# A change to a kernel

A Trainium2 kernel in raw Bass. Each change is traced through the code before it is run; then its result is given, and at the end why.

## The inputs

From the reference program:

~~~python
kernel_name = 'mk_adaln_ffn_d2_seqx_r4_25aa64'
~~~

The reference program's inputs, by name, type and shape:

~~~text
x: float32 [32, 64, 1024]
itok_B_0_15: int32 [32]
L0_cond_weight: float32 [16, 1024, 1024]
L0_ffn_W_base: float32 [1024, 1024]
L0_ffn_b_base: float32 [1024]
L0_ffn_W_router: float32 [8, 1024]
L0_ffn_lora_A: float32 [8, 16, 1024]
L0_ffn_lora_B: float32 [8, 1024, 16]
L1_cond_weights: float32 [16, 64, 64]
L1_ffn_up: float32 [16, 64, 256]
L1_ffn_down: float32 [16, 256, 64]
L1_ffn_perm: int32 [1024]
~~~

## The kernel

This version passes the check below. Parts that the changes do not touch are left out, as marked.

~~~python
from contextlib import ExitStack
import concourse.bass as bass
from concourse import mybir
F32 = mybir.dt.float32
F32R = mybir.dt.float32r
I32 = mybir.dt.int32
ALU = mybir.AluOpType
ACT = mybir.ActivationFunctionType
AX_X = mybir.AxisListType.X
P = 128
SEQS, TOK, D = 32, 64, 1024
IDS = 16
EXPERTS, RANK = 8, 16
HEADS, HD, HIDDEN = 16, 64, 256
ER = EXPERTS * RANK
AR = ER + EXPERTS
KT = D // P
SQ = 32
PAIRS = SEQS // 2
GSEQ = 8
GP = GSEQ // 2
GROUPS = SEQS // GSEQ
GT = GSEQ * TOK
STEPS = KT
LAST = GROUPS * STEPS
XBUF = 4
HALF = D // 2
BIG = -3.0e38
SEQ_BITS = 5
CS = KT // 2
SPLIT_ORDER = (0, 1, 4, 2, 3, 5, 6, 7)
GATHERS = range(PAIRS // 4, PAIRS // 4 + KT)
def build(nc, xT, x_seq, ids, adapters, w_base, b_base, lora_a_router, lora_b, mix, up, down, perm, out):
    ctx = ExitStack()
    with ctx:
        def sem(name):
            return ctx.enter_context(nc.semaphore(name))
        start = (nc.sbuf_base + P - 1) // P * P
        used = [0]
        def region(kib):
            used[0] += int(kib * 1024)
            return start + used[0] - int(kib * 1024)
        def at(offset, name, shape, dt=F32):
            return nc.alloc_sbuf_tensor_at(name, shape, dt, offset=offset)
        weights_at = region(64)
# ... lines 46 to 50 left out
        split_at = region(32)
        base_rows = at(split_at, "base_rows", [P, KT, KT, P])
        c_hi = at(split_at, "c_hi", [P, KT, GT], F32R)
        b_hi = at(split_at + 4 * 4096, "b_hi", [P, KT, P], F32R)
        hw_hi = at(split_at + 5 * 4096, "hw_hi", [P, GT], F32R)
        x_in_at = region(8)
        x_in = at(x_in_at, "x_in", [P, 2, 2, KT, TOK])
        up_raw = at(x_in_at, "up_raw", [P, HIDDEN])
        up_hi = at(x_in_at + 2048, "up_hi", [P, HIDDEN], F32R)
        up_lo = at(x_in_at + 4096, "up_lo", [P, HIDDEN], F32R)
        down_sb = at(x_in_at + 6144, "down_sb", [P, 2, 2, 2, HD])
# ... lines 62 to 75 left out
        act_sb = at(c_tok_at, "act_sb", [P, 4, GT])
        ar_at = region(4.25)
        ar_sb = at(ar_at, "ar_sb", [P, KT, AR])
        y_hi = at(ar_at, "y_hi", [P, GT], F32R)
        y_lo = at(ar_at + 2048, "y_lo", [P, GT], F32R)
        hw_at, b_at = region(8), region(4)
        hw_t = at(hw_at, "hw_t", [P, SEQS * TOK])
        hw_lo = at(hw_at, "hw_lo", [P, SEQS * TOK], F32R)
        b_rows = at(b_at, "b_rows", [P, KT, ER])
        b_lo = at(b_at, "b_lo", [P, KT, P], F32R)
        xres = at(region(8), "xres", [P, XBUF, GT])
        x1_tok = at(region(2), "x1_tok", [P, GT])
        mix_at = region(4)
        mix_sb = at(mix_at, "mix_sb", [P, 2, GP, HD])
        mix_now = at(mix_at + 2048, "mix_now", [P, GP, HD])
# ... lines 91 to 96 left out
        row_in = at(region(0.03125), "row_in", [P, KT], I32)
        row_out = at(region(0.03125), "row_out", [P, KT], I32)
# ... lines 99 to 105 left out
        wide = [ctx.enter_context(nc.psum_tensor(f"wide{i}", [P, 2, GT], F32)) for i in range(2)]
        bank4 = ctx.enter_context(nc.psum_tensor("bank4", [P, GT], F32))
        y_wide = ctx.enter_context(nc.psum_tensor("y_wide", [P, 2, GT], F32))
        bank7 = ctx.enter_context(nc.psum_tensor("bank7", [P, GT], F32))
        banks = [wide[i // 2][:, i % 2, :] for i in range(4)] + \
# ... lines 111 to 115 left out
        sorted_ps = banks[7]
        u_ps, c_ps, d_ps = banks[0:4], banks[4], banks[7]
        y_ps = y_wide[:, :, 0:GT // 2].rearrange("f z (p t) -> f p z t", t=TOK)
        second_ps, tr_ps, last_hw_ps = banks[7], banks[5], banks[5]
        ids_in, sort_ids_in, perm_in, ar_in, b_in, bias_in, mix_in, up_in = (
            sem(n) for n in ("ids_in", "sort_ids_in", "perm_in", "ar_in", "b_in", "bias_in", "mix_in", "up_in"))
        base_in = [sem(f"base_in{j}") for j in range(KT)]
        x_in_in = [sem(f"x_in_in{i}") for i in range(2)]
        slot_in = [[sem(f"slot_in{z}_{k}") for k in range(KT)] for z in range(2)]
        xres_in = [sem(f"xres_in{i}") for i in range(XBUF)]
        stored = [sem(f"stored{i}") for i in range(XBUF)]
        down_in = [sem(f"down_in{i}") for i in range(2)]
        waited = sem("waited")
        mix_ready, mix_begun = sem("mix_ready"), sem("mix_begun")
        ident_ok, consts, number_ok, sorting, placed_ok, sorted_done, order_ok = (
            sem(n) for n in ("ident_ok", "consts", "number_ok", "sorting", "placed_ok", "sorted_done", "order_ok"))
        loads_ok = sem("loads_ok")
        rows_ok, row_in_step, row_out_step = (sem(n) for n in ("rows_ok", "row_in_step", "row_out_step"))
        b_tr, b_hi_ok, b_ok, base_tr, base_turned, base_hi_ok, base_ok = (
            sem(n) for n in ("b_tr", "b_hi_ok", "b_ok", "base_tr", "base_turned", "base_hi_ok", "base_ok"))
# ... lines 136 to 139 left out
        part_used, c_hi_ok, c_lo_ok, hw_hi_ok, hw_lo_ok, up_hi_ok, up_ok = (
            sem(n) for n in ("part_used", "c_hi_ok", "c_lo_ok", "hw_hi_ok", "hw_lo_ok", "up_hi_ok", "up_ok"))
        c_done, x1_ok, tr_done, x1_tok_ok, y_done, y_hi_ok, y_ok = (
            sem(n) for n in ("c_done", "x1_ok", "tr_done", "x1_tok_ok", "y_done", "y_hi_ok", "y_ok"))
        u_done, act_ok, d_done, fin_ok = (sem(n) for n in ("u_done", "act_ok", "d_done", "fin_ok"))
        x_rows = xT.rearrange("d (g t) -> (d g) t", t=GT)
        out_rows = out.rearrange("d (g t) -> (d g) t", t=GT)
        bias_rows = b_base.rearrange("(d a) -> d a", a=1)
        def over_steps(eng, step, first=2):
            for j in range(first):
                step(0, j)
            with eng.Fori(0, GROUPS - 1) as g:
                for j in range(first, STEPS + first):
                    step(g + j // STEPS, j % STEPS)
            for j in range(first, STEPS):
                step(GROUPS - 1, j)
        def last_seqs(eng):
            return [eng.value_load(order[0:1, 2, (z + 1) * PAIRS - 1:(z + 1) * PAIRS], min_val=0, max_val=SEQS - 1)
                    for z in range(2)]
        def c_bank(g, j):
            return second_ps if early(g, j, 2) and j == 1 else c_ps
        def early(g, j, n):
            return isinstance(g, int) and g * STEPS + j < n
        block = ctx.enter_context(nc.Block(no_gpsimd_drain=True))
        @block.sync
        def _(sp):
            sp.dma_start(perm_sb[:, :], perm).then_inc(perm_in, 16)
# ... lines 167 to 169 left out
            def of_order(row, t, z, most):
                return sp.value_load(order[0:1, row, bass.ds(t + z * PAIRS, 1)], min_val=0, max_val=most)
# ... lines 172 to 174 left out
                def rows(z, k):
                    sp.dma_start(ring[:, k, z, :], adapters[bass.ds(which[z], 1), k * P:(k + 1) * P, :]
                                 .rearrange("a p o -> p (a o)")).then_inc(slot_in[z][k], 16)
                def rows_of(lists):
                    for k in range(KT):
                        if changed is not None:
                            sp.wait_ge(block_done, (t - 1) * KT + k + 1)
                        for z in lists:
                            rows(z, k)
# ... lines 184 to 199 left out
            def load_up(j):
                for head in range(2):
                    sp.dma_start(up_raw[head * HD:(head + 1) * HD, :],
                                 up[:, (2 * j + head) * HIDDEN:(2 * j + head + 1) * HIDDEN]).then_inc(up_in, 16)
            def load_down(j):
                sp.dma_start(down_sb[:, j % 2, :, :, :], down[:, 2 * j:2 * j + 2, :, :]).then_inc(down_in[j % 2], 16)
            def load_mix(g, p):
                which = [sp.value_load(ids_sb[0:1, bass.ds(g * GSEQ + 2 * p + z, 1)], min_val=0, max_val=IDS - 1)
                         for z in range(2)]
                for z in range(2):
                    sp.dma_start(mix_sb[z * TOK:(z + 1) * TOK, bass.ds(g % 2, 1), p, :],
                                 mix[bass.ds(which[z], 1), :, :].rearrange("a c d -> c a d")).then_inc(mix_in, 16)
# ... lines 212 to 218 left out
            def step(g, j):
                g1, j1 = g + (j + 1) // STEPS, (j + 1) % STEPS
                sp.wait_ge(up_ok, g * STEPS + j + 1)
                load_up(j1)
                if 2 <= j < 2 + GP and not (isinstance(g, int) and g == GROUPS - 1):
                    if j == 2:
                        sp.wait_ge(mix_ready, g + 1)
                    load_mix(g + 1, j - 2)
                sp.wait_ge(d_done, g * STEPS + j)
                load_down(j1)
# ... lines 229 to 236 left out
        def _(pool):
            def on_its_own():
                pool.sem_inc(waited, 1)
            def gather(dst, table, rows, signal):
                pool.indirect_dma_start(dst, None, table, bass.IndirectOffsetOnAxis(ap=rows, axis=0)) \
                    .then_inc(signal, 16)
            def next_row(rows, stepped, j, n):
                pool.tensor_scalar(rows[:, j:j + 1], rows[:, j:j + 1], 1, None, ALU.add).then_inc(stepped, 1)
                pool.wait_ge(stepped, n + 1)
                on_its_own()
# ... lines 247 to 261 left out
            def keep_pair(t):
                seqs = [pool.value_load(order[0:1, 2, bass.ds(t + z * PAIRS, 1)], min_val=0, max_val=SEQS - 1)
                        for z in range(2)]
                pool.wait_ge(c_pair_ok, t * 2 + 2)
                on_its_own()
                for z in range(2):
                    pool.tensor_copy(c_all[:, :, bass.ds(seqs[z] * TOK, TOK)], c_pair[:, :, z * TOK:(z + 1) * TOK]) \
                        .then_inc(c_kept, 1)
            pool.wait_ge(order_ok, 1)
            for t in range(PAIRS - 1):
                keep_pair(t)
                if t in GATHERS:
                    j = t - GATHERS[0]
                    gather(b_rows[:, j, :], lora_b, perm_sb[:, j:j + 1], b_in)
                    gather(bias[:, j:j + 1], bias_rows, perm_sb[:, j:j + 1], bias_in)
            pool.wait_ge(rows_ok, 2)
            for s in range(XBUF):
                next_row(row_in, row_in_step, s, s)
                gather(xres[:, s, :], x_rows, row_in[:, s:s + 1], xres_in[s])
            def store(g, j):
                next_row(row_out, row_out_step, j, g * STEPS + j)
                pool.wait_ge(fin_ok, g * STEPS + j + 1)
                on_its_own()
                pool.indirect_dma_start(out_rows, bass.IndirectOffsetOnAxis(ap=row_out[:, j:j + 1], axis=0),
                                        xres[:, j % XBUF, :], None).then_inc(stored[j % XBUF], 16)
            def refill(g, j):
                b, nj = j % XBUF, (j + XBUF) % STEPS
                next_row(row_in, row_in_step, nj, g * STEPS + j + XBUF)
                pool.wait_ge(stored[b], (g * (STEPS // XBUF) + j // XBUF + 1) * 16)
                on_its_own()
                gather(xres[:, b, :], x_rows, row_in[:, nj:nj + 1], xres_in[b])
            with pool.Fori(0, GROUPS - 1) as g:
                for j in range(STEPS):
                    store(g, j)
                    refill(g, j)
            for j in range(STEPS):
                store(GROUPS - 1, j)
                if j < STEPS - XBUF:
                    refill(GROUPS - 1, j)
            for b in range(XBUF):
                pool.wait_ge(stored[b], GROUPS * (STEPS // XBUF) * 16)
        @block.tensor
        def _(pe):
            def transposes(dst, srcs, signal):
                for i, src in enumerate(srcs):
                    last = pe.transpose(dst[i // 4][:, (i % 4) * P:(i % 4 + 1) * P], src, ident[:, :])
                last.then_inc(signal, 1)
            def landings(t):
                return [pe.value_load(order[0:1, 4, bass.ds(t + z * PAIRS, 1)], min_val=16, max_val=16 * PAIRS)
                        for z in range(2)]
# ... lines 312 to 323 left out
            def turn(t):
                pe.wait_ge(c_tok_ok, 2)
                transposes(turn_ps, [c_tok[:, k * P:(k + 1) * P] for k in range(KT)], turn_done)
            def router(t):
                pe.wait_ge(c_pair_ok, t * 2 + 2)
                for k in range(KT):
                    for z in range(2):
                        toks = slice(z * TOK, (z + 1) * TOK)
                        last = pe.matmul(router_ps[toks, 0:AR], c_pair[:, k, toks], ar_sb[:, k, :],
                                         start=(k == 0), stop=(k == KT - 1), skip_group_check=True)
                last.then_inc(router_done, 1)
            def turn_hw(t):
                pe.wait_ge(hw_ok, t + 1)
                for z in range(2):
                    half = slice(z * ER // 2, (z + 1) * ER // 2)
                    last = pe.matmul(hw_ps[half, 0:P], hw[:, half], ident[:, :], start=True, stop=True,
                                     skip_group_check=True)
                last.then_inc(hw_tr_done, 1)
            def turn_base(j):
                pe.wait_ge(base_in[j], 16)
                if j >= 2:
                    pe.wait_ge(base_turned, j - 1)
                transposes(base_ps[j % 2], [base_rows[:, j, k, :] for k in range(KT)], base_tr)
            def pair(i, half):
                t = i * 2 + half
                landed = landings(t)
                adapter_blocks(i, half, range(0, 5), landed)
                turn_hw(t - 2)
                router(t - 1)
                adapter_blocks(i, half, range(5, 8), landed)
# ... lines 354 to 392 left out
            def base_lows(g, j, part):
                if j == 0:
                    pe.wait_ge(c_lo_ok, g * CS + part + 1)
                for k in range(part * KT // CS, (part + 1) * KT // CS):
                    last = pe.matmul(c_bank(g, j)[:, :], base_t[:, j, 0, k, :], c_lo[:, k, bass.ds(g * GT, GT)],
                                     start=False, stop=False)
                if j == STEPS - 1:
                    last.then_inc(part_used, 1)
            def base(g, j, part):
                base_leads(g, j, part)
                base_lows(g, j, part)
            def lora(g, j):
                if j == 0:
                    pe.wait_ge(hw_hi_ok, g + 1)
                pe.matmul(c_bank(g, j)[:, :], b_hi[:, j, :], hw_hi[:, :], start=False, stop=False)
                pe.matmul(c_bank(g, j)[:, :], b_lo[:, j, :], hw_hi[:, :], start=False, stop=False)
                if j == 0:
                    pe.wait_ge(hw_lo_ok, g + 1)
                pe.matmul(c_bank(g, j)[:, :], b_hi[:, j, :], hw_lo[:, bass.ds(g * GT, GT)],
                          start=False, stop=True).then_inc(c_done, 1)
            def to_tokens(j):
                transposes([tr_ps], [xres[:, j % XBUF, p * P:(p + 1) * P] for p in range(GP)], tr_done)
            def mix_tokens(g, j):
                pe.wait_ge(x1_tok_ok, g * STEPS + j + 1)
                if j == 0:
                    pe.wait_ge(mix_ready, g + 1)
                pe.sem_inc(mix_begun, 1)
                for p in range(GP):
                    for z in range(2):
                        for h in range(2):
                            last = pe.matmul(y_wide[h * HD:(h + 1) * HD, z, p * TOK:(p + 1) * TOK],
                                             x1_tok[z * TOK:(z + 1) * TOK, p * P + h * HD:p * P + (h + 1) * HD],
                                             mix_now[z * TOK:(z + 1) * TOK, p, :], start=True, stop=True,
                                             skip_group_check=True)
                last.then_inc(y_done, 1)
            def up_heads(g, j):
                pe.wait_ge(up_ok, g * STEPS + j + 1)
                pe.wait_ge(y_hi_ok, g * STEPS + j + 1)
                for n, (w, y) in enumerate(((up_hi, y_hi), (up_lo, y_hi), (up_hi, y_lo))):
                    if n == 2:
                        pe.wait_ge(y_ok, g * STEPS + j + 1)
                    for m in range(2):
                        for head in range(2):
                            rows = slice(head * HD, (head + 1) * HD)
                            last = pe.matmul(u_ps[2 * m + head][:, :], w[rows, m * P:(m + 1) * P], y[rows, :],
                                             start=(n == 0), stop=(n == 2))
                        if n == 2:
                            last.then_inc(u_done, 1)
            def down_heads(g, j):
                pe.wait_ge(down_in[j % 2], (g * (STEPS // 2) + j // 2 + 1) * 16)
                pe.wait_ge(fin_ok, g * STEPS + j)
                for m in range(2):
                    pe.wait_ge(act_ok, (g * STEPS + j) * 4 + 2 * m + 2)
                    for head in range(2):
                        last = pe.matmul(d_ps[head * HD:(head + 1) * HD, :], down_sb[:, j % 2, head, m, :],
                                         act_sb[:, 2 * m + head, :], start=(m == 0), stop=(m == 1),
                                         skip_group_check=True)
                last.then_inc(d_done, 1)
            def first_step():
                pe.wait_ge(base_ok, 1)
                for part in range(CS):
                    base_leads(0, 0, part)
                pe.wait_ge(base_ok, 2)
                pe.wait_ge(hw_t_ok, (PAIRS - 1) * 2)
                base_leads(0, 1, 0)
                base_leads(0, 1, 1)
                pe.wait_ge(hw_ok, PAIRS)
                pe.transpose(last_hw_ps[:, 0:P], hw[:, :], ident[:, :]).then_inc(hw_tr_done, 1)
                base_leads(0, 1, 2)
                base_leads(0, 1, 3)
                for part in range(CS):
                    base_lows(0, 0, part)
                    base_lows(0, 1, part)
                pe.wait_ge(b_ok, 1)
                lora(0, 0)
            def second_step():
                lora(0, 1)
                pe.wait_ge(x1_ok, 1)
                to_tokens(0)
                base(0, 2, 0)
                mix_tokens(0, 0)
                base(0, 2, 1)
                up_heads(0, 0)
            def third_step():
                base(0, 2, 2)
                base(0, 2, 3)
                lora(0, 2)
                mix_tokens(0, 1)
                pe.wait_ge(x1_ok, 2)
                down_heads(0, 0)
                up_heads(0, 1)
            def step(g, j):
                if early(g, j, 1):
                    first_step()
                    return
                if early(g, j, 2):
                    second_step()
                    return
                if early(g, j, 3):
                    third_step()
                    return
                if early(g, j, 6) and j == 5:
                    pe.wait_ge(base_ok, KT)
                g1, j1 = (g, j - 1) if j >= 1 else (g - 1, STEPS - 1)
                g2, j2 = (g, j - 2) if j >= 2 else (g - 1, STEPS + j - 2)
                for part in range(CS):
                    base(g, j, part)
                lora(g, j)
                mix_tokens(g1, j1)
                down_heads(g2, j2)
                up_heads(g1, j1)
            over_steps(pe, step, 6)
            pe.wait_ge(x1_ok, LAST)
            to_tokens(STEPS - 1)
            mix_tokens(GROUPS - 1, STEPS - 1)
            down_heads(GROUPS - 1, STEPS - 2)
            up_heads(GROUPS - 1, STEPS - 1)
            down_heads(GROUPS - 1, STEPS - 1)
        @block.scalar
        def _(act):
            act.dma_start(all_ids[:, :], ids.rearrange("(a s) -> a s", a=1).broadcast_to([SEQS, SEQS])) \
                .then_inc(sort_ids_in, 16)
            act.dma_start(ar_sb[:, :, :], lora_a_router.rearrange("(k p) e -> p k e", p=P)).then_inc(ar_in, 16)
            def out_of_acc(t, half):
                act.wait_ge(block_done, (t + 1) * KT)
                nc.scalar.copy(c_tok[:, 0:HALF], acc[half][0][:, :]).then_inc(c_tok_ok, 1)
            def turned(t):
                act.wait_ge(turn_done, 1)
                act.wait_ge(c_kept, t * 2 + 2)
                nc.scalar.copy(c_pair[:, 0:KT // 2, :], turn_ps[0][:, :].rearrange("p (k t) -> p k t", t=P)) \
                    .then_inc(c_pair_ok, 1)
            def keep_last(half, seqs):
                for z in range(2):
                    nc.scalar.copy(c_all[:, half * KT // 2:(half + 1) * KT // 2, bass.ds(seqs[z] * TOK, TOK)],
                                   turn_ps[half][:, :].rearrange("p (k z t) -> p k z t", z=2, t=TOK)[:, :, z, :]) \
                        .then_inc(last_kept, 1)
            def tanh(t):
                act.wait_ge(gap_ok, t + 1)
                nc.scalar.activation(th, gap, ACT.Tanh, scale=0.5).then_inc(tanh_ok, 1)
            def base_leading(j):
                act.wait_ge(block_done, (PAIRS - 1) * KT + j + 1)
                nc.scalar.copy(base_t[:, j, 0, :, :], base_rows[:, j, :, :]).then_inc(base_hi_ok, 1)
            def load_x(t, half):
                for z in range(2):
                    seq = act.value_load(order[0:1, 2, bass.ds(t + z * PAIRS, 1)], min_val=0, max_val=SEQS - 1)
                    act.dma_start(x_in[:, half, z, :, :],
                                  x_seq[bass.ds(seq, 1), :, :, :].rearrange("a p k t -> p (a k) t")) \
                        .then_inc(x_in_in[half], 16)
            def next_x(t, half):
                act.wait_ge(block_done, (t + 1) * KT)
                load_x(t + 2, half)
# ... lines 544 to 573 left out
            keep_last(0, seqs)
            def c_leading(g, part):
                ks = slice(part * KT // CS, (part + 1) * KT // CS)
                if not (isinstance(g, int) and g == 0):
                    act.wait_ge(part_used, (g - 1) * CS + part + 1)
                nc.scalar.copy(c_hi[:, ks, :], c_all[:, ks, bass.ds(g * GT, GT)]).then_inc(c_hi_ok, 1)
            def hw_leading(g):
                nc.scalar.copy(hw_hi[:, :], hw_t[:, bass.ds(g * GT, GT)]).then_inc(hw_hi_ok, 1)
            def gelu(g, j, i):
                act.wait_ge(u_done, (g * STEPS + j) * 2 + i // 2 + 1)
                nc.scalar.activation(act_sb[:, i, :], u_ps[i][:, :], ACT.Gelu).then_inc(act_ok, 1)
            def x1_tokens(way):
                act.wait_ge(tr_done, way + 1)
                nc.scalar.copy(x1_tok[:, :], tr_ps[:, :]).then_inc(x1_tok_ok, 1)
            def up_leading(g, j):
                act.wait_ge(up_in, (g * STEPS + j) * 32 + 32)
                nc.scalar.copy(up_hi[:, :], up_raw[:, :]).then_inc(up_hi_ok, 1)
            def y_leading(g, j):
                act.wait_ge(y_done, g * STEPS + j + 1)
                nc.scalar.copy(y_hi[:, :].rearrange("f (p z t) -> f p z t", z=2, t=TOK), y_ps).then_inc(y_hi_ok, 1)
            def mix_here(g):
                act.wait_ge(mix_in, (g + 1) * (GSEQ * 16))
                nc.scalar.copy(mix_now[:, :, :], mix_sb[:, bass.ds(g % 2, 1), :, :].rearrange("c a p d -> c (a p) d")) \
                    .then_inc(mix_ready, 1)
            def step(g, j):
                g1, j1 = (g, j - 1) if j >= 1 else (g - 1, STEPS - 1)
                if early(g, j, 1):
                    act.wait_ge(base_ok, 5)
                    act.wait_ge(c_kept, PAIRS * 2)
                    act.wait_ge(last_kept, 4)
                    for part in range(CS):
                        c_leading(g, part)
                    tanh(PAIRS - 1)
                    base_leading(7)
                    up_leading(g, j)
                    act.wait_ge(base_ok, 6)
                    act.wait_ge(hw_t_ok, PAIRS * 2)
                    hw_leading(g)
                    mix_here(g)
                    return
                if j == 0:
                    act.wait_ge(c_done, g * STEPS)
                    hw_leading(g)
                splits = j == STEPS - 1 and not (isinstance(g, int) and g == GROUPS - 1)
                if early(g, j, 2):
                    x1_tokens(0)
                if splits:
                    for part in range(CS):
                        c_leading(g + 1, part)
                y_leading(g1, j1)
                if j == 0:
                    mix_here(g)
                ends = isinstance(g, int) and g == GROUPS - 1 and j == STEPS - 1
                gelu(g1, j1, 0)
                gelu(g1, j1, 1)
                if ends:
                    x1_tokens(1)
                    up_leading(g, j)
                gelu(g1, j1, 2)
                gelu(g1, j1, 3)
                if not ends:
                    up_leading(g, j)
            over_steps(act, step)
            y_leading(GROUPS - 1, STEPS - 1)
            for i in range(4):
                gelu(GROUPS - 1, STEPS - 1, i)
        @block.vector
        def _(dve):
            LINKS = 13
            n_sort = [0]
            def sorted_by(ins):
                n_sort[0] += 1
                ins.then_inc(sorting, 1)
                dve.wait_ge(sorting, n_sort[0])
# ... lines 648 to 680 left out
            def out_of_acc(t, half):
                dve.wait_ge(block_done, (t + 1) * KT)
                nc.vector.tensor_copy(c_tok[:, HALF:D], acc[half][1][:, :]).then_inc(c_tok_ok, 1)
# ... lines 684 to 693 left out
            def turned(t):
                dve.wait_ge(turn_done, 1)
                dve.wait_ge(c_kept, t * 2 + 2)
                nc.vector.tensor_copy(c_pair[:, KT // 2:KT, :],
                                      turn_ps[1][:, :].rearrange("p (k t) -> p k t", t=P)) \
                    .then_inc(c_pair_ok, 1)
            def route(t):
                n = [0]
                def link(ins):
                    n[0] += 1
                    ins.then_inc(chain, 1)
                    dve.wait_ge(chain, t * LINKS + n[0])
# ... lines 706 to 732 left out
            def hw_turned(t, hw_ps=hw_ps):
                seqs = [dve.value_load(order[0:1, 2, bass.ds(t + z * PAIRS, 1)], min_val=0, max_val=SEQS - 1)
                        for z in range(2)]
                dve.wait_ge(hw_tr_done, t + 1)
                for z in range(2):
                    nc.vector.tensor_copy(hw_t[:, bass.ds(seqs[z] * TOK, TOK)], hw_ps[:, z * TOK:(z + 1) * TOK]) \
                        .then_inc(hw_t_ok, 1)
            def keep_last(half, seqs):
                for z in range(2):
                    nc.vector.tensor_copy(c_all[:, half * KT // 2:(half + 1) * KT // 2, bass.ds(seqs[z] * TOK, TOK)],
                                          turn_ps[half][:, :].rearrange("p (k z t) -> p k z t", z=2, t=TOK)[:, :, z, :]) \
                        .then_inc(last_kept, 1)
            def base_rest(j):
                dve.wait_ge(base_hi_ok, j + 1)
                nc.vector.tensor_tensor(base_t[:, j, 1, :, :], base_rows[:, j, :, :],
                                        base_t[:, j, 0, :, :].bitcast(F32), ALU.subtract).then_inc(base_ok, 1)
            def pair(t, half):
                turn_pair(t, half)
                hw_turned(t - 1)
                route(t)
# ... lines 753 to 771 left out
            for h in range(2):
                ks = slice(h * KT // 2, (h + 1) * KT // 2)
                last = nc.vector.tensor_tensor(b_lo[:, ks, :], b_ps[h][:, :].rearrange("p (j o) -> p j o", o=P),
                                               b_hi[:, ks, :].bitcast(F32), ALU.subtract)
            last.then_inc(b_ok, 1)
            dve.wait_ge(bias_in, KT * 16)
            def c_rest(g, part):
                ks = slice(part * KT // CS, (part + 1) * KT // CS)
                dve.wait_ge(c_hi_ok, g * CS + part + 1)
                nc.vector.tensor_tensor(c_lo[:, ks, bass.ds(g * GT, GT)], c_all[:, ks, bass.ds(g * GT, GT)],
                                        c_hi[:, ks, :].bitcast(F32), ALU.subtract).then_inc(c_lo_ok, 1)
            def hw_rest(g):
                dve.wait_ge(hw_hi_ok, g + 1)
                nc.vector.tensor_tensor(hw_lo[:, bass.ds(g * GT, GT)], hw_t[:, bass.ds(g * GT, GT)],
                                        hw_hi[:, :].bitcast(F32), ALU.subtract).then_inc(hw_lo_ok, 1)
            def layer0_out(g, j):
                b = j % XBUF
                dve.wait_ge(c_done, g * STEPS + j + 1)
                dve.wait_ge(xres_in[b], (g * (STEPS // XBUF) + j // XBUF + 1) * 16)
                nc.vector.scalar_tensor_tensor(out=xres[:, b, :], in0=c_bank(g, j)[:, :], scalar=bias[:, j:j + 1],
                                               in1=xres[:, b, :], op0=ALU.add, op1=ALU.add).then_inc(x1_ok, 1)
            def up_rest(g, j):
                dve.wait_ge(up_hi_ok, g * STEPS + j + 1)
                nc.vector.tensor_tensor(up_lo[:, :], up_raw[:, :], up_hi[:, :].bitcast(F32),
                                        ALU.subtract).then_inc(up_ok, 1)
            def y_rest(g, j):
                dve.wait_ge(y_hi_ok, g * STEPS + j + 1)
                nc.vector.tensor_tensor(y_lo[:, :].rearrange("f (p z t) -> f p z t", z=2, t=TOK), y_ps,
                                        y_hi[:, :].bitcast(F32).rearrange("f (p z t) -> f p z t", z=2, t=TOK),
                                        ALU.subtract).then_inc(y_ok, 1)
            def result(g, j):
                b = j % XBUF
                dve.wait_ge(d_done, g * STEPS + j + 1)
                nc.vector.tensor_tensor(xres[:, b, :], d_ps[:, :], xres[:, b, :], ALU.add).then_inc(fin_ok, 1)
            def x1_turned(g, j):
                b = j % XBUF
                dve.wait_ge(x1_ok, g * STEPS + j + 1)
                for q in range(P // SQ):
                    for f in range(P // SQ):
                        last = nc.vector.transpose(
                            x1_tok[q * SQ:(q + 1) * SQ, :].rearrange("p (c f) -> p c f", f=P)[:, :, f * SQ:(f + 1) * SQ],
                            xres[f * SQ:(f + 1) * SQ, b, :].rearrange("p (c q t) -> p c q t", c=GP, t=SQ)[:, :, q, :])
                last.then_inc(x1_tok_ok, 1)
            def step(g, j):
                g1, j1 = (g, j - 1) if j >= 1 else (g - 1, STEPS - 1)
                g3, j3 = (g, j - 3) if j >= 3 else (g - 1, STEPS + j - 3)
                if early(g, j, 1):
                    route(PAIRS - 1)
                    base_rest(SPLIT_ORDER[5])
                    c_rest(g, 0)
                    hw_turned(PAIRS - 1, last_hw_ps)
                    c_rest(g, 1)
                    c_rest(g, 2)
                    hw_rest(g)
                    c_rest(g, 3)
                    layer0_out(g, j)
                    return
                if j == 0:
                    hw_rest(g)
                if not early(g, j, 3):
                    result(g3, j3)
                up_rest(g1, j1)
                if early(g, j, 5) and j >= 3:
                    base_rest(SPLIT_ORDER[j + 3])
                splits = j == STEPS - 1 and not (isinstance(g, int) and g == GROUPS - 1)
                if splits:
                    for part in range(CS - 1):
                        c_rest(g + 1, part)
                layer0_out(g, j)
                y_rest(g1, j1)
                if splits:
                    c_rest(g + 1, CS - 1)
                if not (isinstance(g, int) and g == GROUPS - 1 and j == STEPS - 1):
                    x1_turned(g, j)
            over_steps(dve, step, 5)
            result(GROUPS - 1, STEPS - 3)
            up_rest(GROUPS - 1, STEPS - 1)
            y_rest(GROUPS - 1, STEPS - 1)
            result(GROUPS - 1, STEPS - 2)
            result(GROUPS - 1, STEPS - 1)
def kernel(x, itok_B_0_15, L0_cond_weight, L0_ffn_W_base, L0_ffn_b_base, L0_ffn_W_router, L0_ffn_lora_A,
           L0_ffn_lora_B, L1_cond_weights, L1_ffn_up, L1_ffn_down, L1_ffn_perm):
    import numpy as np
    import concourse.bacc as bacc
    from concourse.bass_utils import run_bass_kernel_spmd
    x, L0_cond_weight, lora_a, lora_b, router, up, down = (
        np.asarray(a) for a in (x, L0_cond_weight, L0_ffn_lora_A, L0_ffn_lora_B, L0_ffn_W_router, L1_ffn_up, L1_ffn_down))
    arrays = {
        "xT": x.reshape(SEQS * TOK, D).T,
        "x_seq": x.reshape(SEQS, TOK, KT, P).transpose(0, 3, 2, 1),
        "ids": np.asarray(itok_B_0_15),
        "adapters": L0_cond_weight.transpose(0, 2, 1),
        "w_base": np.asarray(L0_ffn_W_base),
        "b_base": np.asarray(L0_ffn_b_base),
        "lora_a_router": np.concatenate([lora_a.reshape(ER, D), router], axis=0).T,
        "lora_b": lora_b.transpose(1, 0, 2).reshape(D, ER),
        "mix": np.asarray(L1_cond_weights),
        "up": up.transpose(1, 0, 2).reshape(HD, HEADS * HIDDEN),
        "down": down.reshape(HEADS, 2, P, HD).transpose(2, 0, 1, 3),
        "perm": np.asarray(L1_ffn_perm).reshape(KT, P).T,
    }
    arrays = {k: np.ascontiguousarray(a) for k, a in arrays.items()}
    nc = bacc.Bacc("TRN2", target_bir_lowering=False, num_devices=1)
    args = [nc.dram_tensor(f"{k}_dram", a.shape, mybir.dt.from_np(a.dtype), kind="ExternalInput").ap()
            for k, a in arrays.items()]
    out = nc.dram_tensor("out_dram", (D, SEQS * TOK), F32, kind="ExternalOutput").ap()
    build(nc, *args, out)
    result = run_bass_kernel_spmd(nc, [{f"{k}_dram": a for k, a in arrays.items()}], core_ids=[0])
    return result.results[0]["out_dram"].T.reshape(SEQS, TOK, D)
~~~

## The check

Each version is built for the chip and then run in the instruction-level simulator with its race detector on. The run must end, and the outputs must be finite and agree with the reference within bounds. A version can fail by a data race, a semaphore race, a deadlock, NaN or inf, wrong values, a read of memory that it has not written, or a refusal by the build. The simulator fills memory that was never written with NaN and refuses most reads of bytes that still belong to an earlier tile.

## Change 1, to the kernel above

~~~diff
--- before.py
+++ after.py
@@ -52,7 +52,10 @@
         base_rows = at(split_at, "base_rows", [P, KT, KT, P])
         c_hi = at(split_at, "c_hi", [P, KT, GT], F32R)
         b_hi = at(split_at + 4 * 4096, "b_hi", [P, KT, P], F32R)
-        hw_hi = at(split_at + 5 * 4096, "hw_hi", [P, GT], F32R)
+        hw_hi = at(split_at + 5 * 4096, "hw_hi", [P, 2 * GT], F32R)
+        out_sb = at(split_at + 6 * 4096, "out_sb", [P, GT])
+        act_last = at(weights_at, "act_last", [P, 4, GT])
+        x1_last = at(weights_at + 8192, "x1_last", [P, GT])
         x_in_at = region(8)
         x_in = at(x_in_at, "x_in", [P, 2, 2, KT, TOK])
         up_raw = at(x_in_at, "up_raw", [P, HIDDEN])
@@ -116,14 +119,14 @@
         sorted_ps = banks[7]
         u_ps, c_ps, d_ps = banks[0:4], banks[4], banks[7]
         y_ps = y_wide[:, :, 0:GT // 2].rearrange("f z (p t) -> f p z t", t=TOK)
-        second_ps, tr_ps, last_hw_ps = banks[7], banks[5], banks[5]
+        second_ps, tr_ps, last_hw_ps, last_d_ps = banks[7], banks[5], banks[5], banks[4]
         ids_in, sort_ids_in, perm_in, ar_in, b_in, bias_in, mix_in, up_in = (
             sem(n) for n in ("ids_in", "sort_ids_in", "perm_in", "ar_in", "b_in", "bias_in", "mix_in", "up_in"))
         base_in = [sem(f"base_in{j}") for j in range(KT)]
         x_in_in = [sem(f"x_in_in{i}") for i in range(2)]
         slot_in = [[sem(f"slot_in{z}_{k}") for k in range(KT)] for z in range(2)]
         xres_in = [sem(f"xres_in{i}") for i in range(XBUF)]
-        stored = [sem(f"stored{i}") for i in range(XBUF)]
+        stored = sem("stored")
         down_in = [sem(f"down_in{i}") for i in range(2)]
         waited = sem("waited")
         mix_ready, mix_begun = sem("mix_ready"), sem("mix_begun")
@@ -160,6 +163,14 @@
             return second_ps if early(g, j, 2) and j == 1 else c_ps
         def early(g, j, n):
             return isinstance(g, int) and g * STEPS + j < n
+        def late(g, j, n):
+            return isinstance(g, int) and g * STEPS + j >= LAST - n
+        def act_of(g, j):
+            return act_last if late(g, j, 3) and j % 2 == 1 else act_sb
+        def d_bank(g, j):
+            return last_d_ps if late(g, j, 1) else d_ps
+        def hw_slot(g):
+            return bass.ds((g % 2) * GT, GT)
         block = ctx.enter_context(nc.Block(no_gpsimd_drain=True))
         @block.sync
         def _(sp):
@@ -278,28 +289,26 @@
             for s in range(XBUF):
                 next_row(row_in, row_in_step, s, s)
                 gather(xres[:, s, :], x_rows, row_in[:, s:s + 1], xres_in[s])
-            def store(g, j):
+            def store(g, j, src):
+                pool.indirect_dma_start(out_rows, bass.IndirectOffsetOnAxis(ap=row_out[:, j:j + 1], axis=0),
+                                        src, None).then_inc(stored, 16)
+            def finish(g, j):
+                b, nj = j % XBUF, (j + XBUF) % STEPS
                 next_row(row_out, row_out_step, j, g * STEPS + j)
+                refills = not late(g, j, XBUF)
+                if refills:
+                    next_row(row_in, row_in_step, nj, g * STEPS + j + XBUF)
                 pool.wait_ge(fin_ok, g * STEPS + j + 1)
                 on_its_own()
-                pool.indirect_dma_start(out_rows, bass.IndirectOffsetOnAxis(ap=row_out[:, j:j + 1], axis=0),
-                                        xres[:, j % XBUF, :], None).then_inc(stored[j % XBUF], 16)
-            def refill(g, j):
-                b, nj = j % XBUF, (j + XBUF) % STEPS
-                next_row(row_in, row_in_step, nj, g * STEPS + j + XBUF)
-                pool.wait_ge(stored[b], (g * (STEPS // XBUF) + j // XBUF + 1) * 16)
-                on_its_own()
-                gather(xres[:, b, :], x_rows, row_in[:, nj:nj + 1], xres_in[b])
+                if refills:
+                    gather(xres[:, b, :], x_rows, row_in[:, nj:nj + 1], xres_in[b])
+                store(g, j, out_sb[:, :] if refills else xres[:, b, :])
             with pool.Fori(0, GROUPS - 1) as g:
                 for j in range(STEPS):
-                    store(g, j)
-                    refill(g, j)
+                    finish(g, j)
             for j in range(STEPS):
-                store(GROUPS - 1, j)
-                if j < STEPS - XBUF:
-                    refill(GROUPS - 1, j)
-            for b in range(XBUF):
-                pool.wait_ge(stored[b], GROUPS * (STEPS // XBUF) * 16)
+                finish(GROUPS - 1, j)
+            pool.wait_ge(stored, LAST * 16)
         @block.tensor
         def _(pe):
             def transposes(dst, srcs, signal):
@@ -404,31 +413,31 @@
             def lora(g, j):
                 if j == 0:
                     pe.wait_ge(hw_hi_ok, g + 1)
-                pe.matmul(c_bank(g, j)[:, :], b_hi[:, j, :], hw_hi[:, :], start=False, stop=False)
-                pe.matmul(c_bank(g, j)[:, :], b_lo[:, j, :], hw_hi[:, :], start=False, stop=False)
+                pe.matmul(c_bank(g, j)[:, :], b_hi[:, j, :], hw_hi[:, hw_slot(g)], start=False, stop=False)
+                pe.matmul(c_bank(g, j)[:, :], b_lo[:, j, :], hw_hi[:, hw_slot(g)], start=False, stop=False)
                 if j == 0:
                     pe.wait_ge(hw_lo_ok, g + 1)
                 pe.matmul(c_bank(g, j)[:, :], b_hi[:, j, :], hw_lo[:, bass.ds(g * GT, GT)],
                           start=False, stop=True).then_inc(c_done, 1)
-            def to_tokens(j):
-                transposes([tr_ps], [xres[:, j % XBUF, p * P:(p + 1) * P] for p in range(GP)], tr_done)
-            def mix_tokens(g, j):
+            def to_tokens(j, ps):
+                transposes([ps], [xres[:, j % XBUF, p * P:(p + 1) * P] for p in range(GP)], tr_done)
+            def mix_tokens(g, j, x1_tok=x1_tok):
                 pe.wait_ge(x1_tok_ok, g * STEPS + j + 1)
                 if j == 0:
                     pe.wait_ge(mix_ready, g + 1)
                 pe.sem_inc(mix_begun, 1)
                 for p in range(GP):
                     for z in range(2):
-                        for h in range(2):
-                            last = pe.matmul(y_wide[h * HD:(h + 1) * HD, z, p * TOK:(p + 1) * TOK],
-                                             x1_tok[z * TOK:(z + 1) * TOK, p * P + h * HD:p * P + (h + 1) * HD],
-                                             mix_now[z * TOK:(z + 1) * TOK, p, :], start=True, stop=True,
-                                             skip_group_check=True)
+                        rows = slice(z * TOK, (z + 1) * TOK)
+                        last = pe.matmul(y_wide[:, z, p * TOK:(p + 1) * TOK], x1_tok[rows, p * P:(p + 1) * P],
+                                         mix_now[rows, p, :], start=True, stop=True, skip_group_check=True)
                 last.then_inc(y_done, 1)
             def up_heads(g, j):
-                pe.wait_ge(up_ok, g * STEPS + j + 1)
+                pe.wait_ge(up_hi_ok, g * STEPS + j + 1)
                 pe.wait_ge(y_hi_ok, g * STEPS + j + 1)
                 for n, (w, y) in enumerate(((up_hi, y_hi), (up_lo, y_hi), (up_hi, y_lo))):
+                    if n == 1:
+                        pe.wait_ge(up_ok, g * STEPS + j + 1)
                     if n == 2:
                         pe.wait_ge(y_ok, g * STEPS + j + 1)
                     for m in range(2):
@@ -440,12 +449,13 @@
                             last.then_inc(u_done, 1)
             def down_heads(g, j):
                 pe.wait_ge(down_in[j % 2], (g * (STEPS // 2) + j // 2 + 1) * 16)
-                pe.wait_ge(fin_ok, g * STEPS + j)
+                if not late(g, j, 1):
+                    pe.wait_ge(fin_ok, g * STEPS + j)
                 for m in range(2):
                     pe.wait_ge(act_ok, (g * STEPS + j) * 4 + 2 * m + 2)
                     for head in range(2):
-                        last = pe.matmul(d_ps[head * HD:(head + 1) * HD, :], down_sb[:, j % 2, head, m, :],
-                                         act_sb[:, 2 * m + head, :], start=(m == 0), stop=(m == 1),
+                        last = pe.matmul(d_bank(g, j)[head * HD:(head + 1) * HD, :], down_sb[:, j % 2, head, m, :],
+                                         act_of(g, j)[:, 2 * m + head, :], start=(m == 0), stop=(m == 1),
                                          skip_group_check=True)
                 last.then_inc(d_done, 1)
             def first_step():
@@ -468,19 +478,30 @@
             def second_step():
                 lora(0, 1)
                 pe.wait_ge(x1_ok, 1)
-                to_tokens(0)
+                to_tokens(0, tr_ps)
                 base(0, 2, 0)
                 mix_tokens(0, 0)
                 base(0, 2, 1)
-                up_heads(0, 0)
             def third_step():
                 base(0, 2, 2)
                 base(0, 2, 3)
                 lora(0, 2)
+                up_heads(0, 0)
                 mix_tokens(0, 1)
-                pe.wait_ge(x1_ok, 2)
-                down_heads(0, 0)
-                up_heads(0, 1)
+            def last_steps():
+                g = GROUPS - 1
+                up_heads(g, 5)
+                mix_tokens(g, 6)
+                pe.wait_ge(x1_ok, LAST)
+                to_tokens(7, last_d_ps)
+                down_heads(g, 4)
+                pe.wait_ge(y_ok, LAST - 1)
+                mix_tokens(g, 7, x1_last)
+                up_heads(g, 6)
+                down_heads(g, 5)
+                up_heads(g, 7)
+                down_heads(g, 6)
+                down_heads(g, 7)
             def step(g, j):
                 if early(g, j, 1):
                     first_step()
@@ -495,19 +516,17 @@
                     pe.wait_ge(base_ok, KT)
                 g1, j1 = (g, j - 1) if j >= 1 else (g - 1, STEPS - 1)
                 g2, j2 = (g, j - 2) if j >= 2 else (g - 1, STEPS + j - 2)
+                g3, j3 = (g, j - 3) if j >= 3 else (g - 1, STEPS + j - 3)
                 for part in range(CS):
                     base(g, j, part)
                 lora(g, j)
+                if late(g, j, 1):
+                    last_steps()
+                    return
+                down_heads(g3, j3)
+                up_heads(g2, j2)
                 mix_tokens(g1, j1)
-                down_heads(g2, j2)
-                up_heads(g1, j1)
             over_steps(pe, step, 6)
-            pe.wait_ge(x1_ok, LAST)
-            to_tokens(STEPS - 1)
-            mix_tokens(GROUPS - 1, STEPS - 1)
-            down_heads(GROUPS - 1, STEPS - 2)
-            up_heads(GROUPS - 1, STEPS - 1)
-            down_heads(GROUPS - 1, STEPS - 1)
         @block.scalar
         def _(act):
             act.dma_start(all_ids[:, :], ids.rearrange("(a s) -> a s", a=1).broadcast_to([SEQS, SEQS])) \
@@ -578,13 +597,13 @@
                     act.wait_ge(part_used, (g - 1) * CS + part + 1)
                 nc.scalar.copy(c_hi[:, ks, :], c_all[:, ks, bass.ds(g * GT, GT)]).then_inc(c_hi_ok, 1)
             def hw_leading(g):
-                nc.scalar.copy(hw_hi[:, :], hw_t[:, bass.ds(g * GT, GT)]).then_inc(hw_hi_ok, 1)
+                nc.scalar.copy(hw_hi[:, hw_slot(g)], hw_t[:, bass.ds(g * GT, GT)]).then_inc(hw_hi_ok, 1)
             def gelu(g, j, i):
                 act.wait_ge(u_done, (g * STEPS + j) * 2 + i // 2 + 1)
-                nc.scalar.activation(act_sb[:, i, :], u_ps[i][:, :], ACT.Gelu).then_inc(act_ok, 1)
-            def x1_tokens(way):
+                nc.scalar.activation(act_of(g, j)[:, i, :], u_ps[i][:, :], ACT.Gelu).then_inc(act_ok, 1)
+            def x1_tokens(way, x1_tok, ps):
                 act.wait_ge(tr_done, way + 1)
-                nc.scalar.copy(x1_tok[:, :], tr_ps[:, :]).then_inc(x1_tok_ok, 1)
+                nc.scalar.copy(x1_tok[:, :], ps[:, :]).then_inc(x1_tok_ok, 1)
             def up_leading(g, j):
                 act.wait_ge(up_in, (g * STEPS + j) * 32 + 32)
                 nc.scalar.copy(up_hi[:, :], up_raw[:, :]).then_inc(up_hi_ok, 1)
@@ -611,30 +630,32 @@
                     hw_leading(g)
                     mix_here(g)
                     return
-                if j == 0:
-                    act.wait_ge(c_done, g * STEPS)
-                    hw_leading(g)
-                splits = j == STEPS - 1 and not (isinstance(g, int) and g == GROUPS - 1)
                 if early(g, j, 2):
-                    x1_tokens(0)
+                    x1_tokens(0, x1_tok, tr_ps)
+                    y_leading(g1, j1)
+                    return
+                g2, j2 = (g, j - 2) if j >= 2 else (g - 1, STEPS + j - 2)
+                splits = j == STEPS - 1 and not late(g, j, 1)
                 if splits:
                     for part in range(CS):
                         c_leading(g + 1, part)
+                gelu(g2, j2, 0)
+                gelu(g2, j2, 1)
                 y_leading(g1, j1)
                 if j == 0:
                     mix_here(g)
-                ends = isinstance(g, int) and g == GROUPS - 1 and j == STEPS - 1
-                gelu(g1, j1, 0)
-                gelu(g1, j1, 1)
-                if ends:
-                    x1_tokens(1)
-                    up_leading(g, j)
-                gelu(g1, j1, 2)
-                gelu(g1, j1, 3)
-                if not ends:
-                    up_leading(g, j)
+                if late(g, j, 1):
+                    x1_tokens(1, x1_last, last_d_ps)
+                gelu(g2, j2, 2)
+                gelu(g2, j2, 3)
+                up_leading(g1, j1)
+                if j == 5 and not late(g, j, STEPS):
+                    hw_leading(g + 1)
             over_steps(act, step)
             y_leading(GROUPS - 1, STEPS - 1)
+            for i in range(4):
+                gelu(GROUPS - 1, STEPS - 2, i)
+            up_leading(GROUPS - 1, STEPS - 1)
             for i in range(4):
                 gelu(GROUPS - 1, STEPS - 1, i)
         @block.vector
@@ -783,7 +804,7 @@
             def hw_rest(g):
                 dve.wait_ge(hw_hi_ok, g + 1)
                 nc.vector.tensor_tensor(hw_lo[:, bass.ds(g * GT, GT)], hw_t[:, bass.ds(g * GT, GT)],
-                                        hw_hi[:, :].bitcast(F32), ALU.subtract).then_inc(hw_lo_ok, 1)
+                                        hw_hi[:, hw_slot(g)].bitcast(F32), ALU.subtract).then_inc(hw_lo_ok, 1)
             def layer0_out(g, j):
                 b = j % XBUF
                 dve.wait_ge(c_done, g * STEPS + j + 1)
@@ -800,12 +821,18 @@
                                         y_hi[:, :].bitcast(F32).rearrange("f (p z t) -> f p z t", z=2, t=TOK),
                                         ALU.subtract).then_inc(y_ok, 1)
             def result(g, j):
-                b = j % XBUF
-                dve.wait_ge(d_done, g * STEPS + j + 1)
-                nc.vector.tensor_tensor(xres[:, b, :], d_ps[:, :], xres[:, b, :], ALU.add).then_inc(fin_ok, 1)
+                b, n = j % XBUF, g * STEPS + j
+                to = xres[:, b, :] if late(g, j, XBUF) else out_sb[:, :]
+                dve.wait_ge(d_done, n + 1)
+                if early(g, j, 1):
+                    dve.wait_ge(base_ok, 7)
+                elif not late(g, j, XBUF):
+                    dve.wait_ge(stored, n * 16)
+                nc.vector.tensor_tensor(to, d_bank(g, j)[:, :], xres[:, b, :], ALU.add).then_inc(fin_ok, 1)
             def x1_turned(g, j):
                 b = j % XBUF
                 dve.wait_ge(x1_ok, g * STEPS + j + 1)
+                dve.wait_ge(y_done, g * STEPS + j)
                 for q in range(P // SQ):
                     for f in range(P // SQ):
                         last = nc.vector.transpose(
@@ -826,27 +853,40 @@
                     c_rest(g, 3)
                     layer0_out(g, j)
                     return
-                if j == 0:
-                    hw_rest(g)
+                layer0_out(g, j)
+                if early(g, j, 2):
+                    up_rest(g1, j1)
+                    y_rest(g1, j1)
+                    x1_turned(g, j)
+                    return
+                if late(g, j, 1):
+                    y_rest(g1, j1)
+                    up_rest(g1, j1)
+                    result(g3, j3)
+                    return
+                if j == STEPS - 1:
+                    c_rest(g + 1, 0)
+                    c_rest(g + 1, 1)
+                    result(g3, j3)
+                    c_rest(g + 1, 2)
+                    up_rest(g1, j1)
+                    y_rest(g1, j1)
+                    c_rest(g + 1, 3)
+                    x1_turned(g, j)
+                    return
                 if not early(g, j, 3):
                     result(g3, j3)
+                x1_turned(g, j)
                 up_rest(g1, j1)
-                if early(g, j, 5) and j >= 3:
-                    base_rest(SPLIT_ORDER[j + 3])
-                splits = j == STEPS - 1 and not (isinstance(g, int) and g == GROUPS - 1)
-                if splits:
-                    for part in range(CS - 1):
-                        c_rest(g + 1, part)
-                layer0_out(g, j)
                 y_rest(g1, j1)
-                if splits:
-                    c_rest(g + 1, CS - 1)
-                if not (isinstance(g, int) and g == GROUPS - 1 and j == STEPS - 1):
-                    x1_turned(g, j)
+                if early(g, j, 4):
+                    base_rest(SPLIT_ORDER[j + 4])
+                if j == 5 and not late(g, j, STEPS):
+                    hw_rest(g + 1)
             over_steps(dve, step, 5)
+            y_rest(GROUPS - 1, STEPS - 1)
+            up_rest(GROUPS - 1, STEPS - 1)
             result(GROUPS - 1, STEPS - 3)
-            up_rest(GROUPS - 1, STEPS - 1)
-            y_rest(GROUPS - 1, STEPS - 1)
             result(GROUPS - 1, STEPS - 2)
             result(GROUPS - 1, STEPS - 1)
 def kernel(x, itok_B_0_15, L0_cond_weight, L0_ffn_W_base, L0_ffn_b_base, L0_ffn_W_router, L0_ffn_lora_A,
~~~

### Trace

1. The hunks, in order.
 - SBUF: `hw_hi` grows to `[P, 2 * GT]`. `out_sb` sits at `split_at + 6 * 4096`, `act_last` at `weights_at`, `x1_last` at `weights_at + 8192`.
 - `last_d_ps` names `banks[4]`. `stored` becomes one semaphore.
 - Helpers `late`, `act_of`, `d_bank`, `hw_slot`.
 - Pool: `finish` gathers after `fin_ok` and stores from `out_sb` or `xres`.
 - PE: hw slots, `to_tokens` bank, `mix_tokens` with M=128, `up_heads` waits `up_hi_ok` then `up_ok`, `down_heads` banks, later up/down stages, `last_steps`.
 - ACT: `gelu` one step later, `y_leading` between gelus, `hw_leading(g + 1)` at j == 5, new tail.
 - DVE: `result` to `out_sb`, `y_done` wait in `x1_turned`, new step order and tail.

2. Sizes. `base_rows` has 4096 bytes per j. `hw_hi` is 1024 x 4 = 4096 bytes, exactly block 5, and `out_sb` is 2048 bytes in block 6. Does `out_sb` overwrite a live `base_rows[:, 6]`? The first `result(0, 0)` runs in DVE step 3 and has `dve.wait_ge(base_ok, 7)`. The new `SPLIT_ORDER[j + 4]` gives index 6 at step 2 (block 6) and index 7 at step 3. The seventh `base_ok` is the block 6 read, so this closes.

3. Shared `stored`. Can a later store fill an earlier count? Result n waits `stored` at n*16, and store n needs `fin_ok` n+1, so only stores 0..n-1 exist then. For n=1 that is 16; for n=27 it is 432. From n=28 on, `result` writes `xres` without that wait, and the final wait is 32*16 = 512, the full sum. Each wait requires the full count, which is what the Trainium skill's DMA page asks for.

4. Pool rows and refills. Before `next_row(row_out, ..., j, n)` pool has passed `fin_ok >= n`. Result n-1 waited for stores 0..n-2, so store n-8 has finished reading that column. At n=31 result 27 covers stores up to 26, and store 23 is the one needed. Column `row_in[:, nj]` was last used by the gather for element n-4, whose `xres_in` was awaited by `layer0_out(n-4)` before result n-1. The refill of `xres[b]` follows result n, its last reader, and `layer0_out(n+4)` waits on `xres_in[b]`. Closed.

5. hw slots. ACT writes slot (g+1)%2 at step (g,5), after `y_leading(g,4)` waited for `y_done`. PE reaches that mix after `lora(g,5)`, so group g-1's reads are over. The calls are g+1 = 1, 2, 3 inside the loop, and `late(3,5,8)` skips the last. DVE mirrors this. Counts agree with `hw_hi_ok >= g + 1`.

6. `mix_tokens`. K is 64 and M is 128; z=0 and z=1 use different row halves, but `y_wide[:, z]` puts them in different banks. Output row h*64+f takes column p*128+h*64+f, the former values. Legal, and numerically unchanged.

7. Steady pipeline on PE, step s: base, lora, down(s-3), up(s-2), mix(s-1). `y_leading(s-1)` now sits after only `gelu(s-2, 1)`, which waited for the first of the two `u_done` increments of up(s-2). Can it or `y_rest(s-1)` overwrite `y_hi` or `y_lo` while up(s-2) reads? `act.wait_ge(y_done, g * STEPS + j + 1)` needs mix(s-1), issued after up(s-2). The Trainium skill's TensorE page states that MATMULs start and complete in program order, so up(s-2) is finished. This protection by `y_done` rests on mix(n) following up(n-1).

8. `x1_tok` and u banks. `x1_turned(s)` waits `y_done >= s`, so mix(s-1) has read the old tile. up(n) follows down(n-1), which waits for all four gelus of n-1. In `last_steps` up(29) precedes down(28), but its `up_hi_ok >= 30` comes from `up_leading(29)`, placed after `gelu(28, 3)`. Both close.

9. Early steps. up(0) moves to `third_step`; ACT step 2 runs gelu(0), DVE step 3 runs result(0). The removed `x1_ok >= 2` guarded bank 7. mix(1) needs `x1_tok_ok >= 2`, made by `x1_turned(0, 1)` after `layer0_out(0, 1)`, and down(0) comes after mix(1). Closed. The guard of bank 4 inside `base_leads` is left out and is not guessed.

10. The tail on PE, from `last_steps`: up(29), mix(30), wait `x1_ok` 32, to_tokens, down(28), wait `y_ok` 31, mix(31), up(30), down(29), up(31), down(30), down(31). Here mix(31) comes before up(30), unlike step 7.
 ACT step 31: gelu(29, 0..1), `y_leading(30)`, `x1_tokens(1)`, gelu(29, 2..3), `up_leading(30)`. After it comes `y_leading(GROUPS - 1, STEPS - 1)`, and only then gelu(30).
 Does the tail have a cycle? mix(30) needs `x1_tok_ok` 31 from DVE step 30; mix(31) needs `x1_tokens(1)`, released by `to_tokens`; down(29) needs result(28), present in DVE step 31; up(31) needs `up_leading(31)` after gelu(30). No cycle appears.

11. The bytes of `y_hi` in that tail. up(30) reads them in `((up_hi, y_hi), (up_lo, y_hi), (up_hi, y_lo))`. `y_leading(31)` writes the same single buffer and waits only for `y_done >= 32`. That increment is on mix(31)'s last matmul, before up(30). Are other waits in the way? ACT's earlier waits in step 31 are for u_done of 29, `y_done` 31, `tr_done` 2 and `up_in`; none covers up(30). The first ACT wait on up(30) is in gelu(30), after the write. In the other direction, up(30) waits `up_hi_ok` 31, `y_hi_ok` 31, `up_ok` 31 and `y_ok` 31; none of them holds ACT back. Nothing orders the PE reads with the ACT write.

12. `y_lo` follows the same pattern. DVE step 31 ends with result(28), then `y_rest(31)` waits `y_hi_ok >= 32`, while up(30) in its third pass reads `y_lo` after the already met `y_ok` 31. No u_done stands between them. The `pe.wait_ge(y_ok, LAST - 1)` protects the `y_wide` banks from mix(31), not these SBUF tiles.

13. Remaining tail buffers. `act_last` holds n=29 and 31, and gelu(31) waits for up(31), after down(29). All writes to `act_last` and `x1_last` follow `lora(3, 7)`, so the last weight reads are complete even though lines 46 to 50 are left out. Bank 4 passes from `layer0_out(31)` (x1_ok 32) to the transposes, then ACT's copy, then down(31) behind gelu(31). Closed.

14. Weighing. Storage reuse, counts and early order hold. The unordered pair is `y_leading(31)` writing `y_hi` against up(30) reading it, with the `y_lo` pair following. It does not depend on data and exists on every schedule, so the race detector should report it. Wrong numbers could follow from the same overlap, but the race is met first. The forecast is a data race near the end of the run.

Verdict before the run: it fails with a data race (chance of passing: 5 in 100).

### Result

The version failed with a data race.

~~~text
RaceCondition: Single-core race (core 0)
WRITE(y_hi_80) without proper synchronization with prior op READ(y_hi_80) which is PE instruction #2491, but this WRITE is only synchronized with PE instructions through #2484.
Prior Instruction I-4226 :  PE Matmult out=[dt.float32@wide1_set:[[1024, 128], [1, 512]]] in=[dt.float32r@y_hi_80_set:[[512, 64], [1, 512]], dt.float32r@up_lo_63_set+128:[[256, 64], [1, 128]]] start_tensor_calc=False stop_tensor_calc=False tile_size=(64, 128) tile_position=(0, 0) 
Current Instruction I-4948 : ACT TensorCopy wait:S[y_done]>=32 out=[dt.float32r@y_hi_80_set:[[512, 128], [1, 512]]] in=[dt.float32@y_wide_set:[[1024, 128], [64, 4], [512, 2], [1, 64]]]  update:S[y_hi_ok]++1
~~~

## Trying a fix

Step 11 found this fault: PE #2491, reading `y_hi` beside `up_lo`, is in up(30); ACT's `y_done` wait of 32 reaches only mix(31), consistent with #2484. The repair can order `y_leading(31)` after up(30), `u_done` 62; that also covers `y_lo` from step 12.

~~~diff
--- before.py
+++ after.py
@@ -653,4 +653,5 @@
                     hw_leading(g + 1)
             over_steps(act, step)
+            act.wait_ge(u_done, (LAST - 1) * 2)
             y_leading(GROUPS - 1, STEPS - 1)
             for i in range(4):
~~~

Two `u_done` increments per up make 62 mean that all of up(30) has finished. DVE's `y_rest(31)` follows through `y_hi_ok` 32, so both tiles are safe. The new risk is a cycle, but up(30) needs only `up_leading(30)`, `y_rest(30)` and `up_rest(30)`, all issued without this wait. Increments 63 and 64 come after `y_hi_ok` 32, so the count is safe. A second hidden tail fault remains a small risk. Chance of passing: 90 in 100.

The patched version passed the check.

The run confirms that the added wait leaves no race that the check reports and no deadlock; the patched version was not run on a chip. It cures the fault for both tiles. It gives up the overlap of `y_leading(31)` with up(30). The forecast's "needs only" is too narrow: up(30) also needs `y_leading(30)`, and mix(31) ahead of it needs `x1_tokens(1, x1_last, last_d_ps)`; both precede the wait.

## Why change 1 failed

The rule comes from the message and the code: a buffer that another engine reads may be rewritten only when its last read is ordered before the write, by one wait or by a chain of them. Before the change, an `up_heads` call closed each PE step after the first, so the next step's `mix_tokens` and its `y_done` followed every read of the old tiles.

The Trainium skill's architecture page calls unsynchronised access by independent engines a real hazard, so a chip could give wrong sums (not run).

The trace in hindsight. The forecast before the first run was right. Step 11 decided it; step 7 had already named an order that protected the loop. The result settles the `y_hi` pair. The `y_lo` pair of step 12 follows from the code alone; the patched version orders it through `y_hi_ok`. Step 8 says that up(n) follows down(n-1) and excepts only up(29). In `last_steps` up(30) also precedes down(29), and up(31) precedes down(30). The u banks are still safe: `up_hi_ok` 31 and 32 come from `up_leading(30)` and `up_leading(31)`, placed after `gelu(29, 3)` and `gelu(30, 3)`. Step 13 took `act_last` and `x1_last` to lie over weights whose layout is left out, and step 9 left the bank 4 guard in `base_leads` open. The passing run speaks for both in the simulator only.

To carry over. When a change reorders any part of a software pipeline, recheck each reused tile whose overwrite waits on a different instruction than its last reader: that wait covers the reader only while the reader is ordered before the awaited instruction.
